# A change to a kernel

A Trainium2 kernel in raw Bass. Each change is traced through the code before it is run; then its result is given, and at the end why.

## The inputs

The reference program's inputs, by name, type and shape:

~~~text
x: float32 [8, 192, 64, 64]
L0_conv_w1: float32 [24, 192]
L0_conv_b1: float32 [24]
L0_conv_a1: float32 [1]
L0_conv_w2: float32 [24, 192]
L0_conv_b2: float32 [24]
L0_conv_a2: float32 [1]
L0_conv_wa: float32 [192, 192]
L0_conv_ba: float32 [192]
L0_conv_aa: float32 [1]
L1_conv_m0: float32 [192, 3, 1]
L1_conv_m1: float32 [192, 3, 3]
L1_conv_m2: float32 [192, 3, 3]
L1_conv_m3: float32 [192, 1, 3]
L1_conv_b0: float32 [192, 3, 1]
L1_conv_b1: float32 [192, 3, 1]
L1_conv_b2: float32 [192, 3, 1]
L1_conv_b3: float32 [192, 1, 1]
L1_conv_f0: float32 [192, 3, 1]
L1_conv_f1: float32 [192, 3, 1]
L1_conv_f2: float32 [192, 3, 1]
~~~

## The kernel

This version passes the check below. Parts that the changes do not touch are left out, as marked.

~~~python
from contextlib import ExitStack
import concourse.bass as bass
from concourse import mybir
ALU = mybir.AluOpType
ACT = mybir.ActivationFunctionType
F32 = mybir.dt.float32
F16 = mybir.dt.float16
AX_X = mybir.AxisListType.X
B, C, HW = 8, 192, 64 * 64
CR = C // 8
P = 128
HALF = C // 2
N = 512
BLOCKS = HW // N
NT = N // P
MT = HW // P
PAIRS = MT // 2
# ... lines 18 to 25 left out
START = 1
QK = BLOCKS
VB = PAIRS
BANKS = QK + VB
PW = P + C
COL_A, COL_AA, COL_M, COL_X, COL_H = range(5)
NCOLS = 5
STACK_DMAS = 5
CONST_DMAS = 9
UC = 16
UNITS = C // UC
PER_H = UNITS // 2
HID = 3
HC = 1024
# ... lines 40 to 49 stand in the diff
M0, M1, M2, M3 = 0, 3, 12, 21
M1C, M2C, M3C = 24, 27, 30
M0R, M1R, M2R = 31, 32, 35
NM = 38
# ... lines 54 to 73 left out
def tile(kind, i):
    return FIRST_TILE + 2 * ((min(SPOT[kind, i], len(USES) - 2) + 1) % 3)
def tile_user(kind, i):
    n = SPOT[kind, i]
    return USES[n - 1] if n == len(USES) - 1 else USES[n - 3] if n >= 3 else None
# ... lines 79 to 84 stand in the diff
    with ExitStack() as ctx:
        def sb(name, shape, dt=F32):
            return ctx.enter_context(nc.sbuf_tensor(name, shape, dt))
        def sem(name):
            return ctx.enter_context(nc.semaphore(name))
        xp = sb("xp", [HALF + 1, 2, HW])
        kst = sb("kst", [P, HW], F16)
        qst = sb("qst", [P, HW], F16)
# ... lines 93 to 99 left out
        eye_sb = sb("eye_sb", [P, P])
        eye16 = sb("eye16", [P, P], F16)
        stats1 = sb("stats1", [HALF, 2, BLOCKS, 6])
        stats2 = sb("stats2", [HALF, 2, BLOCKS, 6])
# ... lines 104 to 120 left out
        mx = sb("mx", [P, NT])
        negm = sb("negm", [P, NT])
        rest = sb("rest", [P, NT])
# ... lines 124 to 134 stand in the diff
        scl = sb("scl", [P, UNITS])
        shifted = sb("shifted", [P, 4, UNITS])
        biases = sb("biases", [P, 2, 4, UNITS])
        rowscale = sb("rowscale", [P, UNITS])
# ... lines 139 to 155 stand in the diff
        place = [0]
        second = th2.rearrange("p s d n -> p (s d n)")
        def setup_area(*shape):
# ... lines 159 to 165 left out
        msp, sp_abs, sp_e, sp_u, sp_l = (setup_area(UNITS, NM) for _ in range(5))
        bra = setup_area(UNITS, NB)
        coef, u1, u2, c1, c2 = (setup_area(UNITS, HID) for _ in range(5))
# ... lines 169 to 176 stand in the diff
        set_act = sem("set_act")
        set_gp = sem("set_gp")
# ... lines 179 to 194 left out
        v_done = sem("v_done")
# ... lines 196 to 206 left out
        out_norm = sem("out_norm")
        out_turn = sem("out_turn")
        xr_in = [sem(f"xr_in{s}") for s in range(2)]
        x2_ready = sem("x2_ready")
        x2_stat = sem("x2_stat")
        x2_stored = [sem(f"x2_stored{s}") for s in range(2)]
        x4_in = [sem(f"x4_in{s}") for s in range(X4R)]
        t0_ready = sem("t0_ready")
        side_in = [sem(f"side_in{s}") for s in range(T0R)]
# ... lines 216 to 221 left out
        h3_mm = sem("h3_mm")
        lu_ready = sem("lu_ready")
# ... lines 224 to 230 stand in the diff
        res_ready = sem("res_ready")
        stored = [sem(f"stored{s}") for s in range(XR)]
        def settle(eng):
            eng.wait_ge(consts_in, CONST_DMAS * 16)
# ... lines 235 to 240 left out
        def _(sp):
            for h in range(2):
                sp.dma_start(xp[0:HALF, h, :], x_rows[h * HALF:(h + 1) * HALF, :]).then_inc(x_in[h], 16)
            for dst, src in ((msp, mraw), (gates[:, :, :], fraw), (g6_sb[:, :], g6), (w_raw[:, :, :], wall),
                             (cols_sb[:, :], cols), (eye_sb[:, :], eye), (diag_sb, diag), (bra, braw),
                             (sel_sb[:, :, :], sel)):
# ... lines 247 to 255 stand in the diff
                                 x2d[bass.ds(row + v // 2 * UC, UC), col:col + HC].unsqueeze(0)
                                 .to_broadcast([4, UC, HC])).then_inc(x4_in[v % X4R], 16)
            def load_side(l, row, v):
                if v >= SPLIT:
                    sp.wait_ge(t0_ready, l * SLOTS + 2 * v + 2)
                for a in range(2):
                    col = (v % 2 * 2 + a) * HC
# ... lines 263 to 285 stand in the diff
                    sp.wait_ge(max_rows, pj(BLOCKS, j + 1))
                    sp.dma_start(qst[CR:CR + 3, j * N:(j + 1) * N].rearrange("r (t n) -> r t n", t=NT),
# ... lines 288 to 321 stand in the diff
                sp.wait_ge(proj_mm, b * BANKS + BANKS)
                for h in range(2):
                    sp.dma_start(xp[0:HALF, h, :], x_rows[bass.ds(row_next + h * HALF, HALF), :]
                                 ).then_inc(x_in[h], 16)
                for i in range(2):
                    sp.wait_ge(stacks_in[i], b * STACK_DMAS * 16 + STACK_DMAS * 16)
                for j in range(BLOCKS):
                    if j >= 2:
# ... lines 330 to 338 stand in the diff
                                     mrows[:, :]).then_inc(max_in, 16)
                    if j >= 1:
                        store_x2(b, row, j - 1)
            phase_a(None, None, True)
            phase_b(0, 0, C, None)
            with sp.Fori(0, B - 1) as l:
                row = sp.compute_val(l * C)
                phase_a(l, row, True)
                phase_b(sp.compute_val(l + 1), sp.compute_val(l * C + C), sp.compute_val((l + 2) % B * C), l)
            phase_a(B - 1, (B - 1) * C, False)
# ... lines 349 to 358 stand in the diff
            pool.memset(w1[:, :, :], 0.0)
            pool.memset(w2[:, :, :], 0.0)
            pool.memset(w3[:, :, :], 0.0)
            pool.memset(v_sb[:, :, C:VW], 1.0).then_inc(set_gp, 1)
# ... lines 363 to 375 left out
            def coefficients():
# ... lines 377 to 398 left out
                for i in range(HID):
                    setup(pool.tensor_tensor(coef[:, :, i], msp[:, :, M1C + i], gates[:, :, F0O], ALU.mult))
# ... lines 401 to 418 stand in the diff
                        pool.wait_ge(x2_stored[n // 4], l * 64 + 64)
                    ready = pool.compute_val(pj(BANKS, n + 1))
                    settle(pool)
                    pool.wait_ge(val_ready, ready)
                    pool.tensor_copy(parts, p_val[:, n % 2, :]).then_inc(qk_hi, 1)
                def values(v):
# ... lines 425 to 427 left out
                    pool.wait_ge(val_ready, ready)
                    pool.tensor_copy(v_sb[:, 2 * v:2 * v + 2, 0:C], vals).then_inc(v_hi, 1)
# ... lines 430 to 450 stand in the diff
                    for v in range(V_LEAD):
                        values(v)
                for s in range(SLOTS + 6):
# ... lines 454 to 470 stand in the diff
            act.wait_ge(consts_in, CONST_DMAS * 16)
            act.activation(gates[:, :, :], gates[:, :, :], ACT.Tanh).then_inc(set_act, 1)
            act.wait_ge(set_step, 1)
            act.activation(sp_e, sp_abs, ACT.Exp, scale=-1.0).then_inc(set_act, 1)
# ... lines 475 to 477 left out
                act.wait_ge(gn1_step, b * GN1_STEPS + 6)
                act.activation(gstd[:, :], gvar[:, :], ACT.Sqrt).then_inc(gn1_std, 1)
# ... lines 480 to 491 stand in the diff
                sc = ps[:, 2 * (q % 2):2 * (q % 2) + 2, :]
                act.wait_ge(scored, pairs + (q + 1))
                if q >= 4:
                    act.wait_ge(summed, pairs + (q - 3))
                act.activation(e_hi[:, q % 4, :].rearrange("p (k n) -> p k n", k=2), sc, ACT.Exp)
                if q >= 2:
                    act.wait_ge(lo_ready, pairs + (q - 1))
                act.activation(e_32[:, q % 2, :].rearrange("p (k n) -> p k n", k=2), sc,
                               ACT.Exp).then_inc(full_ready, 1)
# ... lines 501 to 517 stand in the diff
                    w = N if n < QK else 2 * C
# ... lines 519 to 523 left out
                def first_tanh(i):
                    v, d = i // 2, i % 2
                    u = v // 2
                    if d == 0:
                        act.wait_ge(x4_in[v % X4R], l * (HALVES // X4R) * 32 + 32 * (v // X4R + 1))
                        if v >= T0R:
                            act.wait_ge(h1_mm, l * SLOTS + 2 * (v - T0R) + 2)
                    for lo, hi in ((0, 48), (64, 112)) if v < SPLIT else ((0, P),):
                        ins = act.activation(t0[lo:hi, v % T0R, d, :], x4[lo:hi, v % X4R, :], ACT.Tanh,
                                             bias=biases[lo:hi, d, 0, u:u + 1], scale=scl[lo:hi, u:u + 1])
                    ins.then_inc(t0_ready, 1)
                def tanh(kind, c, dst, layer, before, after):
                    u, d, at = c // 4, c % 2, tile(kind, c)
# ... lines 537 to 550 stand in the diff
                if l is not None:
# ... lines 552 to 559 left out
                for s in range(SLOTS + (1 if proj else 6)):
                    if l is not None:
                        if s < SLOTS:
                            if s >= HR1:
                                act.wait_ge(h2_mm, l * SLOTS + s - 1)
                            tanh("h1", s, th1[:, s % HR1, :, :], 1, h1_mm, t1_ready)
                        if 1 <= s <= SLOTS:
                            c = s - 1
                            if c >= HR2:
                                act.wait_ge(h3_mm, l * UNITS + (c - HR2) // 4 + 1)
                            tanh("h2", c, th2[:, c % HR2, :, :], 2, h2_mm, t2_ready)
                        if s + LEAD < SLOTS:
                            first_tanh(s + LEAD)
# ... lines 573 to 585 stand in the diff
                    if l is None:
# ... lines 587 to 613 stand in the diff
            with act.Fori(0, B - 1) as l:
                phase_a(l, True)
# ... lines 616 to 618 left out
        def _(dve):
# ... lines 620 to 647 left out
            def chain(step_sem, base, n, mm, mm_base, std, std_now, stats, m, mean, var, dev, r, a, b):
# ... lines 649 to 655 left out
                bank = 4 if step_sem is gn1_step else 6
# ... lines 657 to 730 left out
            def rows_out(g, bank, first):
                dve.wait_ge(max_turn, g + 1)
# ... lines 733 to 759 stand in the diff
                def value(n):
                    w, col = (N, COL_A) if n < QK else (2 * C, COL_AA)
# ... lines 762 to 764 left out
                    if n >= QK + 2:
                        dve.wait_ge(v_done, pj(VB, n - 1 - QK))
                    dve.scalar_tensor_tensor(p_val[:, n % 2, 0:w], p_neg[:, n % 2, 0:w], omac[:, col:col + 1],
                                             ps[:, n % 2, 0:w], ALU.mult, ALU.add).then_inc(val_ready, 1)
# ... lines 769 to 777 left out
                def gate(kind, c, t, col, before, after):
                    at = tile(kind, c)
                    dve.wait_ge(before, l * SLOTS + c + 1)
                    dve.scalar_tensor_tensor(t, t, gates[:, c // 4, col:col + 1], ps[:, at:at + 2, :],
                                             ALU.mult, ALU.add).then_inc(after, 1)
                if l is None:
# ... lines 784 to 792 stand in the diff
                    settle(dve)
                    dve.wait_ge(x2_stat, seen)
# ... lines 795 to 804 left out
                    next(chain2)
# ... lines 806 to 818 stand in the diff
                    if proj:
                        g = s - FIRST_AT
                        if 0 <= g < FIRST_GROUPS:
                            dve.wait_ge(max_mm, pj(BLOCKS * MAXES, 2 * g + 2))
                            dve.tensor_reduce(mxp[:, 2 * g // BLOCKS, 2 * g % BLOCKS:2 * g % BLOCKS + 2],
                                              ps[:, 0:2, :], AX_X, ALU.max).then_inc(max_red, 2)
# ... lines 825 to 828 left out
            def phase_b(b, l):
                def low(pairs, q):
                    dve.wait_ge(full_ready, pairs + (q + 1))
                    dve.tensor_tensor(e_lo[:, q % 4, :], e_32[:, q % 2, :], e_hi[:, q % 4, :],
                                      ALU.subtract).then_inc(lo_ready, 1)
                def reduce(base, m, bank):
# ... lines 835 to 870 stand in the diff
                            seen = dve.compute_val(b + 2)
                            settle(dve)
# ... lines 873 to 884 stand in the diff
            phase_a(None, True)
            phase_b(0, None)
# ... lines 887 to 891 left out
        def _(pe):
# ... lines 893 to 911 left out
            def turn_max(g, bank):
# ... lines 913 to 928 stand in the diff
                if user is None:
# ... lines 930 to 935 left out
            def third_layer(l, u):
                at = tile("h3", u)
                gated = pe.compute_val(l * SLOTS + 4 * u + 4)
                reader, read = tile_free(l, "h3", u)
                settle(pe)
# ... lines 941 to 951 stand in the diff
                def bank_free(n):
                    if n >= 2:
                        pe.wait_ge(val_ready, pj(BANKS, n - 1))
                def qk_bank(n):
                    if n == 0:
                        pe.wait_ge(ws_ready, pj(1, 1))
                        if l is not None:
                            pe.wait_ge(full_ready, l * BLOCKS * PAIRS + BLOCKS * PAIRS)
# ... lines 960 to 975 left out
                def first_layer(s):
                    u, v, d, at = s // 4, s // 2, s % 2, tile("h1", s)
# ... lines 978 to 982 left out
                    reader, read = tile_free(l, "h1", s)
# ... lines 984 to 992 left out
                def second_layer(c):
                    u, at = c // 4, tile("h2", c)
                    gated = pe.compute_val(l * SLOTS + c + 1)
                    reader, read = tile_free(l, "h2", c)
                    settle(pe)
                    pe.wait_ge(h1_ready, gated)
                    pe.wait_ge(reader, read)
# ... lines 1000 to 1007 left out
                else:
# ... lines 1009 to 1015 stand in the diff
                        qk_bank(2)
# ... lines 1017 to 1068 left out
            def phase_b(b, l):
                def max_tile(base, q_col, m, bank, evacuated):
                    if m >= 2:
# ... lines 1072 to 1088 stand in the diff
                        if p + 2 < PAIRS or not last:
                            pe.wait_ge(full_ready, pairs + (p + 1))
# ... lines 1091 to 1093 left out
                        pe.wait_ge(lo_ready, pairs + (p + 1))
                        if p == 0 and first:
                            pe.wait_ge(v_done, b * VB + VB)
# ... lines 1097 to 1103 stand in the diff
                        if last and p == 5:
                            averages1(b + 1, 1)
# ... lines 1106 to 1132 left out
                        if not first and p in (12, 13):
                            if p == 12:
# ... lines 1135 to 1146 stand in the diff
            phase_a(None, True)
            phase_b(0, None)
# ... lines 1149 to 1158 left out
    for k, which in enumerate((2, 2, 1, 1)):
# ... lines 1160 to 1198 left out
    x2d = nc.dram_tensor("x2d", (B * C, HW), F32).ap()
# ... lines 1200 to 1203 left out
~~~

## The check

Each version is built for the chip and then run in the instruction-level simulator with its race detector on. The run must end, and the outputs must be finite and agree with the reference within bounds. A version can fail by a data race, a semaphore race, a deadlock, NaN or inf, wrong values, a read of memory that it has not written, or a refusal by the build. The simulator fills memory that was never written with NaN and refuses most reads of bytes that still belong to an earlier tile.

## Change 1, to the kernel above

~~~diff
--- before.py
+++ after.py
@@ -40,10 +40,12 @@
 HALVES = 2 * UNITS
 SLOTS = 4 * UNITS
 CHUNKS = 4
-X4R, T0R, HR1, HR2, XR = 3, 3, 2, 6, 4
+X4R, T0R, HR1, HR2, XR, LUR = 3, 3, 2, 5, 4, 6
 LEAD = 4
-SPLIT = 2
+SPLIT = 1
+LATER = 6
 V_LEAD = 6
+PLACE = (0, 2, 1, 3, 4, 6, 5, 7)
 FIRST_TILE = 2
 FIRST_AT = 22
 FIRST_GROUPS = MAXES // 2
@@ -79,6 +81,10 @@
 def max_tiles(p, first):
     per, begin = (4, 3) if first else (PER_STEP, 0)
     return list(range(max(per * (p - begin), 0), min(max(per * (p - begin + 1), 0), MAXES)))
+def own_banks(g):
+    return 4 + 2 * (g % 2)
+def out_bank(j, h):
+    return own_banks(j + 1) + 1 - h
 def program(nc, x, wall, cols, g6, sel, eye, diag, mraw, fraw, braw, x2d, out):
     x_rows = x.rearrange("b c h w -> (b c) (h w)")
     out_rows = out.rearrange("b c h w -> (b c) (h w)")
@@ -124,11 +130,10 @@
         mparts = sb("mparts", [P, 3, NT], F16)
         mrows = sb("mrows", [3 * NT, P], F16)
         rden = sb("rden", [P, NT])
-        warm = sb("warm", [P, 1])
         w1 = sb("w1", [P, UNITS, 64])
         w1s = sb("w1s", [P, UNITS, 64])
         w2 = sb("w2", [P, UNITS, 64])
-        w3 = sb("w3", [P, UNITS, 5 * UC])
+        w3 = sb("w3", [P, UNITS, 2 * UC])
         gates = sb("gates", [P, UNITS, NF])
         k3 = sb("k3", [P, 4, UNITS])
         kc = sb("kc", [P, 2, 4, UNITS])
@@ -139,17 +144,16 @@
         shared = sb("shared", [P, 4 * N])
         xr = shared[0:HALF, :].rearrange("p (s h n) -> p s h n", s=2, h=2)
         kq = shared[:, :].bitcast(F16)
-        o_sb = sb("o_sb", [P, 2, NT, C])
-        p_neg = sb("p_neg", [P, 2, N])
-        p_val = sb("p_val", [P, 2, N])
+        o_sb = sb("o_sb", [P, NT, C])
         th1 = sb("th1", [P, HR1, 2, N])
         th2 = sb("th2", [P, HR2, 2, N])
-        lu = sb("lu", [P, 2, 2, N])
+        lu = sb("lu", [P, LUR, 2, N])
+        p_neg, p_val = lu[:, LUR - 2, :, :], lu[:, LUR - 1, :, :]
         lu_sign = sb("lu_sign", [P, N])
         res = sb("res", [P, XR, N])
-        arena = sb("arena", [P, (X4R + 2 * T0R) * HC])
-        x4 = arena[:, 0:X4R * HC].rearrange("p (s n) -> p s n", s=X4R)
-        t0 = arena[:, X4R * HC:(X4R + 2 * T0R) * HC].rearrange("p (s d n) -> p s d n", s=T0R, d=2)
+        x4 = sb("x4", [P, X4R, HC])
+        arena = sb("arena", [P, 2 * T0R * HC])
+        t0 = arena.rearrange("p (s d n) -> p s d n", s=T0R, d=2)
         e_hi = arena[:, 0:4 * N].bitcast(F16).rearrange("p (s n) -> p s n", s=4)
         e_lo = arena[:, 4 * N:8 * N].bitcast(F16).rearrange("p (s n) -> p s n", s=4)
         e_32 = arena[:, 8 * N:12 * N].rearrange("p (s n) -> p s n", s=2)
@@ -169,8 +173,6 @@
         prod = setup_area(UNITS)
         diag_sb = setup_area(4, UC)
         ps = ctx.enter_context(nc.psum_tensor("ps", [P, 8, N], F32))
-        def own_banks(g):
-            return 4 + 2 * (g % 2)
         consts_in = sem("consts_in")
         set_step = sem("set_step")
         coef_step = sem("coef_step")
@@ -224,7 +226,8 @@
         sum_ready = sem("sum_ready")
         sign_ready = sem("sign_ready")
         signed_ready = sem("signed_ready")
-        sig_ready = sem("sig_ready")
+        half_ready = sem("half_ready")
+        twice_ready = sem("twice_ready")
         dif_ready = sem("dif_ready")
         size_ready = sem("size_ready")
         res_in = [sem(f"res_in{s}") for s in range(XR)]
@@ -247,9 +250,9 @@
                 sp.dma_start(dst, src).then_inc(consts_in, 16)
             def store_x2(b, row, j):
                 sp.wait_ge(x2_stat, b * 2 * BLOCKS + 2 * j + 2)
-                sp.dma_start(x2d[bass.ds(row, C), j * N:(j + 1) * N].rearrange("(h p) n -> p h n", h=2),
+                sp.dma_start(x2d[bass.ds(row, C), PLACE[j] * N:(PLACE[j] + 1) * N].rearrange("(h p) n -> p h n", h=2),
                              xr[:, j % 2, :, :]).then_inc(x2_stored[j % 2], 16)
-            def load_x4(l, row, v):
+            def load_x4(row, v):
                 for a in range(2):
                     col = (v % 2 * 2 + a) * HC
                     sp.dma_start(x4[64 * a:64 * a + 64, v % X4R, :],
@@ -263,23 +266,25 @@
                     sp.dma_start(t0[64 * a + 48:64 * a + 64, v % T0R, :, :],
                                  x2d[bass.ds(row + v // 2 * UC, UC), col:col + HC].unsqueeze(1)
                                  .to_broadcast([UC, 2, HC])).then_inc(side_in[v % T0R], 16)
-            def chunked(dram, row, u):
-                return dram[bass.ds(row + u * UC, UC), :].rearrange("c (k n) -> k c n", n=N)
             def load_res(l, row, u):
-                if u >= XR:
-                    sp.wait_ge(stored[u % XR], l * (UNITS // XR) * 16 + u // XR * 16)
-                sp.dma_start(res[:, u % XR, :], chunked(x2d, row, u)).then_inc(res_in[u % XR], 16)
+                freed = sp.compute_val(l * (UNITS // XR) * 16 + u // XR * 16 + START)
+                settle(sp)
+                sp.wait_ge(stored[u % XR], freed)
+                for g in range(4):
+                    chunks = x2d[bass.ds(row + u * UC, UC), g // 2 * 2 * HC:(g // 2 + 1) * 2 * HC]
+                    sp.dma_start(res[32 * g:32 * g + 32, u % XR, :],
+                                 chunks.rearrange("c (a k n) -> k a c n", a=2, n=N)[g % 2]).then_inc(res_in[u % XR], 16)
             def store(l, row, u):
                 sp.wait_ge(res_ready, l * UNITS + u + 1)
-                sp.dma_start(chunked(out_rows, row, u), res[:, u % XR, :]).then_inc(stored[u % XR], 16)
+                sp.dma_start(out_rows[bass.ds(row + u * UC, UC), :].rearrange("c (k n) -> k c n", n=N), res[:, u % XR, :]).then_inc(stored[u % XR], 16)
             def phase_a(l, row, proj):
                 pj = counter(l)
-                def stack(i, part):
-                    if part == 0:
+                def stack(i, k):
+                    if k == 0:
                         sp.wait_ge(qk_done, pj(QK, 4 * i + 4))
                     w = HW // 2
                     dst, to, first, rows = ((kst, 0, 0, 2), (qst, 2, 2, 2), (kst, 2, 0, 2), (qst, 0, 3, 1),
-                                            (qst, 1, 2, 1))[part]
+                                            (qst, 1, 2, 1))[k]
                     sp.dma_start(dst[to * SUB:(to + rows) * SUB, i * w:(i + 1) * w],
                                  kq[first * SUB:(first + rows) * SUB, i * w:(i + 1) * w]).then_inc(stacks_in[i], 16)
                 def rows_in(j):
@@ -288,34 +293,34 @@
                                  mrows[:, :]).then_inc(max_in, 16)
                 if l is None:
                     for i in range(2):
-                        for part in range(STACK_DMAS):
-                            stack(i, part)
+                        for k in range(STACK_DMAS):
+                            stack(i, k)
                 else:
-                    load_x4(l, row, 0)
-                    load_x4(l, row, 2)
+                    now = UNITS - LATER if proj else UNITS
                     sp.wait_ge(summed, l * BLOCKS * PAIRS + BLOCKS * PAIRS)
                     load_side(l, row, 0)
                     store_x2(l, row, BLOCKS - 1)
                     for s in range(2):
                         sp.wait_ge(x2_stored[s], l * 64 + 64)
-                    load_x4(l, row, 1)
-                    load_side(l, row, 1)
+                    load_x4(row, 1)
                     for v in range(HALVES):
                         if v >= SPLIT:
                             load_side(l, row, v)
                         elif v + X4R < HALVES:
-                            sp.wait_ge(t0_ready, l * SLOTS + 2 * v + 2)
+                            read = sp.compute_val(l * SLOTS + 2 * v + 2)
+                            sp.wait_ge(t0_ready, read)
+                            settle(sp)
                         if v + X4R < HALVES:
-                            load_x4(l, row, v + X4R)
-                        if v >= 8 and v % 2 == 0:
+                            load_x4(row, v + X4R)
+                        if v >= 8 and v % 2 == 0 and v // 2 - 4 < now:
                             store(l, row, v // 2 - 4)
-                        if v % 2 == 1 and v >= 3:
+                        if v % 2 == 1 and v >= 3 and v // 2 - 1 < now:
                             load_res(l, row, v // 2 - 1)
                         if proj and 2 <= v < 2 + 2 * STACK_DMAS:
                             stack((v - 2) // STACK_DMAS, (v - 2) % STACK_DMAS)
                 if proj:
                     rows_in(0)
-                if l is not None:
+                if l is not None and not proj:
                     store(l, row, UNITS - 4)
                     load_res(l, row, UNITS - 1)
             def phase_b(b, row, row_next, l):
@@ -330,9 +335,17 @@
                         sp.wait_ge(x2_stored[j % 2], b * 64 + 16 * (j // 2))
                     sp.dma_start(xr[:, j % 2, :, :], x_rows[bass.ds(row, C), j * N:(j + 1) * N]
                                  .rearrange("(h p) n -> p h n", h=2)).then_inc(xr_in[j % 2], 16)
-                    if l is not None and j == 0:
-                        for u in range(UNITS - 3, UNITS):
-                            store(l, row - C, u)
+                    if l is not None and j < LATER:
+                        load_res(l, row - C, UNITS - LATER + j)
+                    if l is not None and 1 <= j <= LATER:
+                        store(l, row - C, UNITS - LATER + j - 1)
+                    if j == BLOCKS - 1:
+                        if l is not None:
+                            read = sp.compute_val(l * SLOTS + SLOTS)
+                            sp.wait_ge(t0_ready, read)
+                            settle(sp)
+                        for v in (0, 2):
+                            load_x4(row, v)
                     if j + 1 < BLOCKS:
                         sp.wait_ge(max_rows, b * BLOCKS + j + 2)
                         sp.dma_start(qst[CR:CR + 3, (j + 1) * N:(j + 2) * N].rearrange("r (t n) -> r t n", t=NT),
@@ -349,10 +362,10 @@
             for u in range(UNITS - 3, UNITS):
                 store(B - 1, (B - 1) * C, u)
             for s in range(XR):
-                sp.wait_ge(stored[s], B * (UNITS // XR) * 16)
+                sp.wait_ge(stored[s], B * (UNITS // XR) * 16 + START)
         @block.gpsimd
         def _(pool):
-            for counted in (out_norm, out_turn, x2_ready):
+            for counted in (out_norm, out_turn, x2_ready, *stored):
                 pool.sem_inc(counted, START)
             pool.memset(xp[HALF:HALF + 1, 1, :], 1.0).then_inc(set_gp, 1)
             pool.wait_ge(set_gp, 1)
@@ -401,18 +414,40 @@
                     setup(pool.tensor_scalar(coef[:, :, i], coef[:, :, i], cols_sb[:, COL_H:COL_H + 1], None, ALU.mult))
                     setup(pool.tensor_scalar(prod, u1[:, :, i], cols_sb[:, COL_X:COL_X + 1], None, ALU.mult))
                     setup(pool.tensor_tensor(coef[:, :, i], coef[:, :, i], prod, ALU.add))
-                for u in range(UNITS):
-                    for i in range(HID):
-                        pool.tensor_scalar(w1[:, u, i * UC:(i + 1) * UC], diag_sb[:, 0, :], coef[:, u, i:i + 1], None,
-                                           ALU.mult)
-                        pool.tensor_scalar(w2[:, u, i * UC:(i + 1) * UC], diag_sb[:, 1, :],
-                                           msp[:, u, M2C + i:M2C + i + 1], None, ALU.mult)
-                    for half in range(2):
-                        ins = pool.tensor_scalar(w3[:, u, (1 + 2 * half) * UC:(2 + 2 * half) * UC], diag_sb[:, 2 + half, :],
-                                                 msp[:, u, M3C:M3C + 1], None, ALU.mult)
+                def spread(w, n, which, factors):
+                    shape = [P, UNITS, UC]
+                    return pool.tensor_tensor(w[:, :, n * UC:(n + 1) * UC],
+                                              diag_sb[:, which, :].unsqueeze(1).to_broadcast(shape),
+                                              factors.unsqueeze(2).to_broadcast(shape), ALU.mult)
+                for i in range(HID):
+                    spread(w1, i, 0, coef[:, :, i])
+                    spread(w2, i, 1, msp[:, :, M2C + i])
+                for a in range(2):
+                    ins = spread(w3, a, 2 + a, msp[:, :, M3C])
                 ins.then_inc(set_gp, 1)
+            def sums(l, u):
+                pool.wait_ge(lu_ready, l * UNITS + u + 1)
+                if u >= 1:
+                    pool.wait_ge(signed_ready, l * UNITS + u)
+                pool.tensor_tensor(lu_sign[:, :], lu[:, u % LUR, 0, :], lu[:, u % LUR, 1, :], ALU.add
+                                   ).then_inc(sum_ready, 1)
+            def signs(l, u):
+                pool.wait_ge(sign_ready, l * UNITS + u + 1)
+                pool.tensor_tensor(lu[:, u % LUR, 0, :], lu[:, u % LUR, 0, :], lu_sign[:, :], ALU.mult)
+                pool.tensor_tensor(lu[:, u % LUR, 1, :], lu[:, u % LUR, 1, :], lu_sign[:, :], ALU.mult
+                                   ).then_inc(signed_ready, 1)
+            def difference(l, u):
+                pool.wait_ge(half_ready, l * UNITS + u + 1)
+                pool.tensor_tensor(lu[:, u % LUR, 0, :], lu[:, u % LUR, 1, :], lu[:, u % LUR, 0, :], ALU.subtract
+                                   ).then_inc(twice_ready, 1)
+                twice = pool.compute_val(l * UNITS + u + 1)
+                settle(pool)
+                pool.wait_ge(twice_ready, twice)
+                pool.tensor_scalar(lu[:, u % LUR, 0, :], lu[:, u % LUR, 0, :], 0.5, None, ALU.mult
+                                   ).then_inc(dif_ready, 1)
             def phase_a(l, proj):
                 pj = counter(l)
+                now = UNITS - LATER if proj else UNITS
                 def queries(n):
                     parts = kq[:, n * N:(n + 1) * N]
                     if l is not None and n % 4 == 0:
@@ -430,21 +465,6 @@
                     pool.wait_ge(v_hi, pj(VB, v + 1))
                     pool.tensor_tensor(v_sb[:, 2 * v:2 * v + 2, VW:VW + C], vals, v_sb[:, 2 * v:2 * v + 2, 0:C],
                                        ALU.subtract).then_inc(v_done, 1)
-                def sums(u):
-                    pool.wait_ge(lu_ready, l * UNITS + u + 1)
-                    if u >= 1:
-                        pool.wait_ge(signed_ready, l * UNITS + u)
-                    pool.tensor_tensor(lu_sign[:, :], lu[:, u % 2, 0, :], lu[:, u % 2, 1, :], ALU.add
-                                       ).then_inc(sum_ready, 1)
-                def signs(u):
-                    pool.wait_ge(sign_ready, l * UNITS + u + 1)
-                    pool.tensor_tensor(lu[:, u % 2, 0, :], lu[:, u % 2, 0, :], lu_sign[:, :], ALU.mult)
-                    pool.tensor_tensor(lu[:, u % 2, 1, :], lu[:, u % 2, 1, :], lu_sign[:, :], ALU.mult
-                                       ).then_inc(signed_ready, 1)
-                def difference(u):
-                    pool.wait_ge(sig_ready, l * UNITS + u + 1)
-                    pool.tensor_tensor(lu[:, u % 2, 0, :], lu[:, u % 2, 1, :], lu[:, u % 2, 0, :], ALU.subtract
-                                       ).then_inc(dif_ready, 1)
                 if proj:
                     for n in range(QK):
                         queries(n)
@@ -454,17 +474,23 @@
                     if proj and s + V_LEAD < VB:
                         values(s + V_LEAD)
                     u = (s - 5) // 4
-                    if l is not None and 0 <= u < UNITS:
+                    if l is not None and 0 <= u < now:
                         if (s - 5) % 4 == 0:
-                            sums(u)
+                            sums(l, u)
                         if (s - 5) % 4 == 1:
-                            signs(u)
+                            signs(l, u)
                         if (s - 5) % 4 == 2:
-                            difference(u)
+                            difference(l, u)
+            def phase_b(l):
+                for u in range(UNITS - LATER, UNITS):
+                    sums(l, u)
+                    signs(l, u)
+                    difference(l, u)
             phase_a(None, True)
             coefficients()
-            with pool.Fori(0, B - 1) as b:
-                phase_a(b, True)
+            with pool.Fori(0, B - 1) as l:
+                phase_a(l, True)
+                phase_b(l)
             phase_a(B - 1, False)
         @block.scalar
         def _(act):
@@ -480,12 +506,12 @@
             def deviation2(l):
                 act.wait_ge(gn2_step, l * GN2_STEPS + 6)
                 act.activation(gstd2[:, :], gvar2[:, :], ACT.Sqrt).then_inc(gn2_std, 1)
-            def normalise(b, j, slot):
+            def normalise(b, j):
                 act.wait_ge(den_ready, b * BLOCKS + j + 1)
                 act.wait_ge(out_turn, b * 2 * BLOCKS + 2 * j + START)
                 for t in range(NT):
-                    ins = act.activation(o_sb[:, slot, t, :],
-                                         ps[:, own_banks(slot) + t // 2, (t % 2) * 256:(t % 2) * 256 + C],
+                    ins = act.activation(o_sb[:, t, :],
+                                         ps[:, own_banks(j) + t // 2, (t % 2) * 256:(t % 2) * 256 + C],
                                          ACT.Copy, scale=rden[:, t:t + 1])
                 ins.then_inc(out_norm, 1)
             def exps(pairs, q):
@@ -501,17 +527,9 @@
             def sign(l, u):
                 act.wait_ge(sum_ready, l * UNITS + u + 1)
                 act.activation(lu_sign[:, :], lu_sign[:, :], ACT.Sign).then_inc(sign_ready, 1)
-            def sigmoid(l, u):
+            def halves(l, u):
                 act.wait_ge(signed_ready, l * UNITS + u + 1)
-                act.activation(lu[:, u % 2, :, :], lu[:, u % 2, :, :], ACT.Sigmoid, scale=-1.0).then_inc(sig_ready, 1)
-            def logits(l, u):
-                act.wait_ge(h3_mm, l * UNITS + u + 1)
-                if u >= 2:
-                    act.wait_ge(res_ready, l * UNITS + u - 1)
-                for d in range(2):
-                    ins = act.activation(lu[:, u % 2, d, :], ps[:, tile("h3", u) + d, :], ACT.Identity,
-                                         bias=biases[:, d, 3, u:u + 1])
-                ins.then_inc(lu_ready, 1)
+                act.activation(lu[:, u % LUR, :, :], lu[:, u % LUR, :, :], ACT.Tanh, scale=-0.5).then_inc(half_ready, 1)
             def phase_a(l, proj):
                 pj = counter(l)
                 def negative(n):
@@ -537,14 +555,14 @@
                     act.wait_ge(before, l * SLOTS + c + 1)
                     act.activation(dst, ps[:, at:at + 2, :], ACT.Tanh, bias=biases[:, d, layer, u:u + 1]
                                    ).then_inc(after, 1)
+                now = UNITS - LATER if proj else UNITS
                 if l is not None:
-                    normalise(l, BLOCKS - 1, 1)
+                    normalise(l, BLOCKS - 1)
                 if proj:
                     for n in range(3):
                         negative(n)
                 if l is not None:
                     deviation2(l)
-                    act.activation(warm[:, :], rden[:, 0:1], ACT.Sigmoid)
                 if proj:
                     for n in range(3, 5 if l is not None else QK + V_LEAD):
                         negative(n)
@@ -573,13 +591,11 @@
                         if s == SLOTS and proj:
                             exps(pj(BLOCKS * PAIRS, 0), 0)
                         u = (s - 5) // 4
-                        if 0 <= u < UNITS:
-                            if (s - 5) % 4 == 0:
-                                logits(l, u)
+                        if 0 <= u < now:
                             if (s - 5) % 4 == 1:
                                 sign(l, u)
                             if (s - 5) % 4 == 2:
-                                sigmoid(l, u)
+                                halves(l, u)
                     if proj and s + V_LEAD < VB:
                         negative(QK + s + V_LEAD)
                 if proj:
@@ -587,27 +603,20 @@
                         exps(0, 0)
                     exps(pj(BLOCKS * PAIRS, 0), 1)
             def phase_b(b, l):
-                def body(before, parity, first, final):
-                    pairs = act.compute_val(b * BLOCKS * PAIRS + before * PAIRS)
+                for j in range(BLOCKS):
+                    pairs = act.compute_val(b * BLOCKS * PAIRS)
                     for p in range(PAIRS):
-                        if p == 0 and not first:
-                            normalise(b, before, 1 - parity)
-                        if p + 2 < PAIRS or not final:
-                            exps(pairs, (0 if first else PAIRS) + p + 2)
-                        if first and l is not None:
-                            if p == 1:
-                                logits(l, UNITS - 1)
-                            if p == 3:
-                                sign(l, UNITS - 1)
-                            if p == 5:
-                                sigmoid(l, UNITS - 1)
-                        if final and p == 5:
+                        if p == 0 and j > 0:
+                            normalise(b, j - 1)
+                        if p + 2 < PAIRS or j + 1 < BLOCKS:
+                            exps(pairs, j * PAIRS + p + 2)
+                        if l is not None and j < LATER:
+                            if p == 4:
+                                sign(l, UNITS - LATER + j)
+                            if p == 7:
+                                halves(l, UNITS - LATER + j)
+                        if j + 1 == BLOCKS and p == 5:
                             deviation1(b + 1)
-                body(0, 0, True, False)
-                with act.Fori(0, (BLOCKS - 2) // 2) as jj:
-                    body(act.compute_val(jj * 2), 1, False, False)
-                    body(act.compute_val(jj * 2 + 1), 0, False, False)
-                body(BLOCKS - 2, 1, False, True)
             deviation1(0)
             phase_a(None, True)
             phase_b(0, None)
@@ -733,27 +742,39 @@
                 if not first:
                     dve.wait_ge(max_in, g * 16)
                 dve.tensor_copy(mrows[:, :], ps[0:3 * NT, bank, 0:P // 2].bitcast(F16)).then_inc(max_rows, 1)
-            def denominators(b, j, bank):
+            def denominators(b, j):
+                bank = own_banks(j)
                 dve.wait_ge(summed, b * BLOCKS * PAIRS + j * PAIRS + PAIRS)
                 dve.wait_ge(out_norm, b * BLOCKS + j + START)
                 sums = ps[:, bank:bank + 2, :].rearrange("p k (t n) -> p k t n", t=2)
                 dve.reciprocal(rden[:, :].rearrange("p (k t) -> p k t", k=2), sums[:, :, :, C]).then_inc(den_ready, 1)
-            def add_half(b, j, slot, h, bank):
+            def add_half(b, j, h):
+                bank, slot = out_bank(j, h), j % 2
                 if h == 0:
-                    dve.wait_ge(xr_in[slot], b * 64 + (j - slot) * 8 + 16)
+                    dve.wait_ge(xr_in[slot], b * 64 + j // 2 * 16 + 16)
                 dve.wait_ge(out_turn, b * 2 * BLOCKS + 2 * j + h + 1 + START)
                 xs = xr[:, slot, h, :]
                 dve.tensor_tensor(xs, ps[0:HALF, bank, :], xs, ALU.add).then_inc(x2_ready, 1)
                 dve.wait_ge(x2_ready, b * 2 * BLOCKS + 2 * j + h + 1 + START)
-                dve.bn_stats(stats2[:, h, bass.ds(j, 1), :].rearrange("p a n -> p (a n)"), xs).then_inc(x2_stat, 1)
+                dve.bn_stats(stats2[:, h, j, :], xs).then_inc(x2_stat, 1)
+            def logits(l, u, last):
+                dve.wait_ge(h3_mm, l * UNITS + u + 1)
+                if u >= LUR:
+                    dve.wait_ge(res_ready, l * UNITS + u - LUR + 1)
+                elif u == LUR - 2 and not last:
+                    dve.wait_ge(v_done, l * VB + (VB + VB))
+                for d in range(2):
+                    ins = dve.tensor_scalar(lu[:, u % LUR, d, :], ps[:, tile("h3", u) + d, :],
+                                            biases[:, d, 3, u:u + 1], None, ALU.add)
+                ins.then_inc(lu_ready, 1)
             def result(l, u):
+                half = lu[:, u % LUR, 0, :]
                 dve.wait_ge(dif_ready, l * UNITS + u + 1)
-                dve.scalar_tensor_tensor(lu[:, u % 2, 0, :], lu[:, u % 2, 0, :], -1.0, lu[:, u % 2, 0, :],
-                                         ALU.mult, ALU.max).then_inc(size_ready, 1)
+                dve.scalar_tensor_tensor(half, half, -1.0, half, ALU.mult, ALU.max).then_inc(size_ready, 1)
                 dve.wait_ge(size_ready, l * UNITS + u + 1)
-                dve.wait_ge(res_in[u % XR], l * (UNITS // XR) * 16 + (u // XR + 1) * 16)
-                dve.scalar_tensor_tensor(res[:, u % XR, :], lu[:, u % 2, 0, :], 1e-6, res[:, u % XR, :], ALU.max,
-                                         ALU.add).then_inc(res_ready, 1)
+                dve.wait_ge(res_in[u % XR], (l * (UNITS // XR) + (u // XR + 1)) * 4 * 16)
+                dve.scalar_tensor_tensor(res[:, u % XR, :], half, 1e-6, res[:, u % XR, :], ALU.max, ALU.add
+                                         ).then_inc(res_ready, 1)
             def phase_a(l, proj):
                 pj = counter(l)
                 chain2 = gn2(l) if l is not None else None
@@ -784,9 +805,9 @@
                     for n in range(QK + V_LEAD):
                         query(n)
                 else:
-                    denominators(l, BLOCKS - 1, own_banks(1))
-                    add_half(l, BLOCKS - 1, 1, 0, 5)
-                    add_half(l, BLOCKS - 1, 1, 1, 4)
+                    denominators(l, BLOCKS - 1)
+                    add_half(l, BLOCKS - 1, 0)
+                    add_half(l, BLOCKS - 1, 1)
                     if proj:
                         query(0)
                     seen = dve.compute_val(l * 2 * BLOCKS + 2 * BLOCKS)
@@ -806,13 +827,16 @@
                     if proj:
                         for n in range(4, QK + V_LEAD):
                             query(n)
+                now = UNITS - LATER if proj else UNITS
                 for s in range(SLOTS + (1 if proj else 5)):
                     if l is not None:
                         if s < SLOTS:
                             gate("h1", s, th1[:, s % HR1, :, :], F1O, t1_ready, h1_ready)
                         if 1 <= s <= SLOTS:
                             gate("h2", s - 1, th2[:, (s - 1) % HR2, :, :], F2O, t2_ready, h2_ready)
-                        if s >= 8 and s % 4 == 0 and (s < SLOTS or not proj):
+                        if s >= 5 and s % 4 == 1:
+                            logits(l, (s - 5) // 4, not proj)
+                        if s >= 8 and s % 4 == 0 and s // 4 - 2 < now:
                             result(l, s // 4 - 2)
                     if proj and s + V_LEAD < VB:
                         value(QK + s + V_LEAD)
@@ -835,36 +859,37 @@
                     dve.wait_ge(max_mm, base + (m + 1))
                     dve.tensor_reduce(mxp[:, m // BLOCKS, m % BLOCKS:m % BLOCKS + 1], ps[:, bank + m % 2, :],
                                       AX_X, ALU.max).then_inc(max_red, 1)
-                def body(before, parity, first, last):
-                    j = before + (0 if first else 1)
+                low(dve.compute_val(b * BLOCKS * PAIRS), 0)
+                for j in range(BLOCKS):
+                    first, last = j == 0, j + 1 == BLOCKS
                     pairs = dve.compute_val(b * BLOCKS * PAIRS + j * PAIRS)
                     maxes = dve.compute_val(b * BLOCKS * MAXES + j * MAXES + MAXES)
                     nxt = dve.compute_val(b * BLOCKS + j + 1)
-                    col = dve.compute_val(j * N)
-                    free = own_banks(1 - parity)
+                    free = own_banks(j + 1)
                     chain1 = gn1(dve.compute_val(b + 1)) if last else None
                     for p in range(PAIRS):
                         if p == 0 and not first:
-                            denominators(b, before, free)
+                            denominators(b, j - 1)
                         if p == 12 and not last:
                             rows_out(nxt, free, False)
                         if p + 1 < PAIRS or not last:
                             low(pairs, p + 1)
+                        if first and l is not None and p == 1:
+                            logits(l, UNITS - 1, False)
                         if not last:
                             for m in max_tiles(p, first):
                                 reduce(maxes, m, free)
                             if p == 11:
                                 split_max(nxt, maxes)
                         if not first and p in (13, 14):
-                            add_half(b, before, 1 - parity, p - 13, free + 1 - (p - 13))
-                        if first and l is not None and p in (1, 9):
-                            result(l, UNITS - 2 + p // 9)
+                            add_half(b, j - 1, p - 13)
+                        if l is not None and j < LATER and p == 10:
+                            result(l, UNITS - LATER + j)
                         if p in ((0, 1) if last else (14, 15)):
                             h = p % 2
                             if first:
                                 dve.wait_ge(x_in[h], b * 16 + 32)
-                            ins = dve.bn_stats(stats1[:, h, bass.ds(j, 1), :].rearrange("p a n -> p (a n)"),
-                                               xp[0:HALF, h, bass.ds(col, N)])
+                            ins = dve.bn_stats(stats1[:, h, j, :], xp[0:HALF, h, j * N:(j + 1) * N])
                             if last and h == 1:
                                 ins.then_inc(x_stat, 1)
                         if last and p == 2:
@@ -873,12 +898,6 @@
                             dve.wait_ge(x_stat, seen)
                         if last and p in (2, 4, 6, 8, 10):
                             next(chain1)
-                low(dve.compute_val(b * BLOCKS * PAIRS), 0)
-                body(0, 0, True, False)
-                with dve.Fori(0, (BLOCKS - 2) // 2) as jj:
-                    body(dve.compute_val(jj * 2), 1, False, False)
-                    body(dve.compute_val(jj * 2 + 1), 0, False, False)
-                body(BLOCKS - 2, 1, False, True)
             dve.wait_ge(x_stat, 1)
             for _ in gn1(0):
                 pass
@@ -913,16 +932,16 @@
                 pe.wait_ge(max_step, g * MAX_STEPS + MAX_STEPS)
                 pe.transpose(ps[0:3 * NT, bank, 0:P // 2].bitcast(F16), mparts[:, :, :]
                              .rearrange("p r t -> p (r t)"), eye16[:, :]).then_inc(max_turn, 1)
-            def turn_out(slot, h, bank):
+            def turn_out(j, h):
                 for t in range(NT):
-                    ins = pe.transpose(ps[0:HALF, bank, t * P:(t + 1) * P],
-                                       o_sb[:, slot, t, h * HALF:(h + 1) * HALF], eye_sb[:, :])
+                    ins = pe.transpose(ps[0:HALF, out_bank(j, h), t * P:(t + 1) * P],
+                                       o_sb[:, t, h * HALF:(h + 1) * HALF], eye_sb[:, :])
                 ins.then_inc(out_turn, 1)
             def scores(q_col, q):
                 for i in range(2):
                     m = (2 * q + i) % MT
                     ins = pe.matmul(ps[:, 2 * (q % 2) + i, :], kst[:, m * P:(m + 1) * P],
-                                    qst[:, bass.ds(q_col, N)], start=True, stop=True)
+                                    qst[:, q_col:q_col + N], start=True, stop=True)
                 ins.then_inc(scored, 1)
             def tile_free(l, kind, i):
                 user = tile_user(kind, i)
@@ -941,11 +960,9 @@
                 pe.wait_ge(h2_ready, gated)
                 pe.wait_ge(reader, read)
                 for d in range(2):
-                    for k in range(2):
-                        for h in range(2):
-                            c = 4 * u + 2 * h + d
-                            ins = pe.matmul(ps[64 * h:64 * h + 64, at + d, :], w3[:, u, (1 - k) * UC:(5 - k) * UC],
-                                            th2[:, c % HR2, k, :], start=(k == 0), stop=(k == 1))
+                    for g in range(4):
+                        ins = pe.matmul(ps[32 * g:32 * g + 32, at + d, :], w3[:, u, :],
+                                        th2[:, (4 * u + g // 2 * 2 + d) % HR2, g % 2, :], start=True, stop=True)
                 ins.then_inc(h3_mm, 1)
             def phase_a(l, proj):
                 pj = counter(l)
@@ -1009,7 +1026,7 @@
                     pe.wait_ge(out_norm, l * BLOCKS + BLOCKS + START)
                     pe.wait_ge(x2_ready, l * 2 * BLOCKS + 2 * BLOCKS - 2 + START)
                     for h in range(2):
-                        turn_out(1, h, 5 - h)
+                        turn_out(BLOCKS - 1, h)
                     if proj:
                         qk_bank(0)
                         qk_bank(1)
@@ -1072,17 +1089,16 @@
                         pe.wait_ge(max_red, base + (m - 1))
                     elif evacuated is not None:
                         pe.wait_ge(out_norm, evacuated + START)
-                    pe.matmul(ps[:, bank + m % 2, :], qst[:, bass.ds(q_col + (m // BLOCKS) * P, P)],
+                    pe.matmul(ps[:, bank + m % 2, :], qst[:, q_col + m // BLOCKS * P:q_col + (m // BLOCKS + 1) * P],
                               kst[:, (m % BLOCKS) * N:(m % BLOCKS + 1) * N], start=True, stop=True
                               ).then_inc(max_mm, 1)
-                def body(before, parity, first, last):
-                    j = before + (0 if first else 1)
+                for j in range(BLOCKS):
+                    first, last = j == 0, j + 1 == BLOCKS
                     pairs = pe.compute_val(b * BLOCKS * PAIRS + j * PAIRS)
                     maxes = pe.compute_val(b * BLOCKS * MAXES + j * MAXES + MAXES)
                     blocks = pe.compute_val(b * BLOCKS + j)
-                    q_col = pe.compute_val(j * N)
-                    q_next = pe.compute_val(j * N + N)
-                    mine, free = own_banks(parity), own_banks(1 - parity)
+                    q_col, q_next = j * N, j * N + N
+                    mine, free = own_banks(j), own_banks(j + 1)
                     for p in range(PAIRS):
                         if p == 12 and not last:
                             turn_max(blocks + 1, free)
@@ -1097,7 +1113,7 @@
                             if l is not None:
                                 pe.wait_ge(h2_ready, l * SLOTS + SLOTS - 1)
                         if p == 0 and not first:
-                            pe.wait_ge(x2_ready, b * 2 * BLOCKS + 2 * before + START)
+                            pe.wait_ge(x2_ready, b * 2 * BLOCKS + 2 * (j - 1) + START)
                         if last and p == 3:
                             pe.wait_ge(out_norm, blocks + START)
                             averages1(b + 1, 0)
@@ -1135,12 +1151,7 @@
                                 pe.wait_ge(out_norm, blocks + START)
                             elif not last:
                                 pe.wait_ge(max_rows, blocks + 2)
-                            turn_out(1 - parity, p - 12, free + 1 - (p - 12))
-                body(0, 0, True, False)
-                with pe.Fori(0, (BLOCKS - 2) // 2) as jj:
-                    body(pe.compute_val(jj * 2), 1, False, False)
-                    body(pe.compute_val(jj * 2 + 1), 0, False, False)
-                body(BLOCKS - 2, 1, False, True)
+                            turn_out(j - 1, p - 12)
             for k in range(2):
                 averages1(0, k)
             shifts(0)
~~~

### Trace

1. Hunks in order.
- Constants: X4R 3, T0R 3, HR2 6 to 5, LUR 6, SPLIT 2 to 1, LATER 6, PLACE.
- own_banks moves out, and out_bank is new.
- `warm` goes, w3 narrows, o_sb loses its slot axis. p_neg and p_val become lu slots 4 and 5. x4 leaves the arena.
- sig_ready becomes half_ready and twice_ready.
- SP: x2d placement, load_res in four DMAs, `stored` offset by START, units 6..11 moved to phase_b, early load_x4.
- Pool: spread(), and sums/signs/difference in phase_b.
- ACT: halves replaces sigmoid, logits leave, normalise uses one o_sb, phase_b is unrolled.
- DVE: logits added, add_half and denominators take j, the loop is unrolled.
- PE: turn_out(j, h), third layer by quadrants, unrolled loop.

2. Does the placement agree with the third layer? Half h, side a and k sit at x2d column position 4h+2a+k. PLACE swaps the two low bits, so that position holds block 4h+2k+a. The new third layer writes rows 32g with g=2h+k and a inside, so the row group is 4h+2k+a, the natural block. load_res picks `"c (a k n) -> k a c n"` at [g%2] within half g//2, which is position 4h+2a+k again. The two orders match, and out is stored in natural order.

3. w3 legality. Output rows 32g start at 0/32/64/96, the legal column tiles in the Trainium skill's TensorE page. w3 columns 0:16 and 16:32 are both written by spread with diag rows 2 and 3. Each output has one start=True matmul per quadrant and column range, so no accumulation depends on another quadrant.

4. HR2=5: does c=5 find its slot free? ACT waits h3_mm >= l*12+(5-5)//4+1 = l*12+1, and unit 0 contains c=0. c=9 waits for 2, covering c=4. The reads `(4*u + g//2*2 + d) % HR2` use the same ring. The setup area falls to 5120 floats. Its printed parts are 5*456 + 5*36 + 12 + 64 = 2536 floats, plus bra, whose width NB is left out, so the total cannot be formed.

5. lu slots 4 and 5 against p_neg and p_val. Projection ends at s=9 (s+6<16). logits(4) comes at s=21 and waits v_done >= l*16+32, the end of the values for block l+1. In the other direction, u=10 and 11 are finished by result at j=4 and 5 of phase_b. The next negative(0) on ACT follows normalise(l, 7), which waits den_ready, an increment issued by DVE after those results. That is an ordered hand-over. For u=6..11, logits waits res_ready of u-6. result(5) is at s=28, before logits(6) at s=29.

6. Arena: t0 slots 0, 1, 2 now equal e_hi, e_lo, e_32, with 6144 floats in all. ACT exps(0) at s==SLOTS follows tanh h1(47), which waits h1_mm for all 48. First tanh and side load 0 follow the full summed count. x4 slots 0 and 2 are loaded early at j=7 after t0_ready l*48+48. They read positions 0..3, which are blocks 0..3, and the x2_stored >= b*64+48 waits at j=6 and 7 cover those.

7. res ring. j=0: load_res(6) needs store(2), done in phase_a. j=4: load_res(10) needs store(6), issued at j=1. j=5: load_res(11) needs store(7) at j=2. j=6 stores 11. res_in rises by 64 per unit and the wait is (3l+u//4+1)*64. `stored` begins at 1 and the waits carry +1. The Trainium skill's DMA rules ask that a DMA semaphore be 0 at first use; this is a possible objection, though the arithmetic itself is consistent.

8. Chain for the late units: logits(11) on DVE at j=0 p=1, sign at ACT p=4, halves p=7, result p=10. Each comes after its supplier's program point. The PE point of third_layer(11) is left out. Pool computes (t1-t0)*0.5 with t=tanh(-x/2), equal to the sigmoid difference.

9. Now out_bank. The new lines are `own_banks(g)` = 4+2*(g%2) and `out_bank(j, h)` = own_banks(j+1)+1-h. In phase_a the call is turn_out(7, h), giving own_banks(8)+1-h = 5-h, the same as the old `turn_out(1, h, 5 - h)`. Does the phase_b call agree as well? The old call was `turn_out(1 - parity, p - 12, free + 1 - (p - 12))`. Parity was j%2: body(0,0) is j=0, body(0,1) is j=1, body(1,0) is j=2, body(6,1) is j=7. So free = own_banks(j+1), and the bank was free+1-h.

10. The new call is `turn_out(j - 1, p - 12)`, which gives own_banks(j)+1-h. Numbers:
- j=1: mine = own_banks(1) = 6,7 and free = 4,5. The old banks were 5 then 4. The new ones are 7 then 6.
- j=2: mine = 4,5; old 7,6; new 5,4.
- j=6: mine = 4,5; new 5,4.
- j=7: mine = 6,7; new 7,6.

Every phase_b turn now lands in `mine` instead of `free`.

11. Is `mine` really live at p=12,13? The accumulation matmuls are partly left out, but printed lines fix their bank. normalise(b, j) reads `own_banks(j)`, denominators(b, j) reads own_banks(j) after summed reaches b*128+16j+16, and the maxima for the next block use `free`. So block j is summed in own_banks(j) over p=0..15. At j=1, p=12 the transposes overwrite rows 0..95 of bank 7 in the middle of that sum, and at p=13 those of bank 6. The partial sums are lost.

12. Who orders the DVE access? `add_half(b, j - 1, p - 13)` uses the same out_bank. It waits xr_in and out_turn, then reads ps[0:96, 7, :], and next ps[0:96, 6, :]. PE after turn_out goes on with the pair matmuls of p=13, 14, 15 into banks 6 and 7. Its printed waits there are full_ready, lo_ready and, at p=13 before the second turn, max_rows. It meets x2_ready only at `p == 0 and not first` of the next block, and that wait asks for 2*(j-1). Could lo_ready order them by chance? At p=13 DVE issues low(14) before add_half(…, 0), so lo_ready for pairs 13 and 14 can be met while the read is pending. Nothing makes PE's pair-13 write wait for the DVE read of bank 7. This is a PE write against a DVE read in the same bank and quadrants, which the Trainium skill's PSUM page names as a collision. At j=7 the same banks are hit.

13. Remaining places. spread's operands are SBUF tensors broadcast over free dims on Pool. DVE logits reads PSUM with an SBUF scalar and writes fp32 SBUF. The single o_sb: normalise(j) waits den_ready, which DVE raises in the next block after add_half has waited for the earlier turns, so it is covered.

14. Weighing: the wrong bank in steps 9 to 12 is met in the first image at block 1, on every schedule. It leaves an unordered PE write and DVE read in one bank, and would also spoil the sums. The race detector should report this before any output comparison. The `stored` offset and the unseen third_layer position are weaker. Forecast: a data race in PSUM banks 6 and 7.

Verdict before the run: it fails with a data race (chance of passing: 7 in 100).

### Result

The version failed with a data race.

~~~text
PsumBankConflict: PSUM bank conflict (core 0): DVE READ(ps) and the earlier PE WRITE(ps) both use PSUM bank 7, partitions 0-31, and nothing orders them: the earlier instruction is PE instruction #959 and engine DVE is only synchronized with PE instructions through #945.
Prior Instruction I-10408 :  PE Matmult out=[dt.float32@ps_set+3840:[[4096, 128], [1, 193]]] in=[dt.float16@v_sb_set+10036:[[12352, 128], [1, 193]], dt.float16@arena_set+5504:[[12288, 128], [1, 128]]] start_tensor_calc=False stop_tensor_calc=False tile_size=(128, 128) tile_position=(0, 0) 
Current Instruction I-5441 : DVE TensorTensor wait:S[out_turn]>=2 out=[dt.float32@shared_set:[[2048, 96], [1, 512]]] in=[dt.float32@ps_set+3584:[[4096, 96], [1, 512]], dt.float32@shared_set:[[2048, 96], [1, 512]]] op=AluOpType.add  update:S[x2_ready]++1
~~~

## Trying a fix

Steps 9 to 12 found it: `out_turn`>=2 is `add_half(0, 0, 0)` in block 1, reading bank 7, while PE #959 (193 columns at 3840) sums there. Turns need `own_banks(j)` in phase_b; `turn_out(BLOCKS - 1, h)` can keep banks 5 and 4. One definition serves both engines.

~~~diff
--- before.py
+++ after.py
@@ -85,5 +85,5 @@
     return 4 + 2 * (g % 2)
 def out_bank(j, h):
-    return own_banks(j + 1) + 1 - h
+    return own_banks(j if j + 1 < BLOCKS else j + 1) + 1 - h
 def program(nc, x, wall, cols, g6, sel, eye, diag, mraw, fraw, braw, x2d, out):
     x_rows = x.rearrange("b c h w -> (b c) (h w)")
~~~

Blocks 0 to 6 are turned in the banks that the next block calls `free`, and block 7 in 5 and 4, as before the change; `add_half` follows through the same function. No count or space changes. The risk is a fault hidden so far: the `stored` semaphores starting at 1, the early `load_x4`, or the late units' unseen `third_layer` position. The bank order itself is the one that passed, so passing is somewhat more likely than not. Chance of passing: 70 in 100.

The patched version passed the check.

The run confirms the helper as the fault and the patch as its cure, in the simulator only, since the patched version was not run on a chip. No order is added, and the change keeps its single `o_sb`, its unrolled loops and its late units. Passing in the arguments of `turn_out` and `add_half` the bank that each caller means would do too, at more places. The late units and the `stored` offset passed only together with the rest.

## Why change 1 failed

The deciding rule is from the Trainium skill's PSUM page: two engines that use one bank and quadrant must be ordered, whatever columns they touch. Before the change, `free + 1 - (p - 12)` kept each turn off the pair being summed. A chip would be harmed: that page makes a PE write against a DVE read a `PSUM_COLLISION` when the two overlap in time, and by the code the transposes also overwrite live partial sums, whatever the timing of the read. Those wrong sums were not run.

The trace in hindsight. The forecast was right, by the real cause. Steps 9 and 10 decided it by comparing the old and new bank for each block, and step 12 named the unordered DVE read; these steps hold.

Step 11's bank for the value matmuls was inferred from the readers, since the matmul lines are partly left out; the address of the PE write in the message settles it. Step 8 left the PE point of unit 11 open, and step 4 could not form the setup total; the patched version builds and passes with both. Step 7's `stored` offset of START stays in the patched version, so the checker accepts it; that settles nothing about the chip.

To carry over. When a bank argument is replaced by a helper of a block index, evaluate old and new for an inner block and for the last one: here the call outside the loop agreed, while every call inside it hit the bank pair still accumulating.
